# A change to a kernel

A Trainium2 kernel in raw Bass. Each change is traced through the code before it is run; then its result is given, and at the end why.

## The inputs

From the reference program:

~~~python
kernel_name = 'mk_xattn_ffn_d1_seqx_r8_c3c947'
~~~

The reference program's inputs, by name, type and shape:

~~~text
x: float32 [16, 128, 256]
ctx_2048: float32 [16, 128, 256]
L0_xattn_time_decay: float32 [256]
L0_xattn_time_first: float32 [256]
L0_ffn_W1: float32 [1024, 256]
L0_ffn_W2: float32 [256, 1024]
~~~

## The kernel

This version passes the check below. Lines that stand in the diff are not repeated here, as marked.

~~~python
from contextlib import ExitStack
import concourse.bass as bass
from concourse import mybir
P = 128
EPS = 1e-5
Q_SCALE = 0.1
Q_MAX = 32767.0
Q_MIN = -32768.0
ALU = mybir.AluOpType
ACT = mybir.ActivationFunctionType
F32 = mybir.dt.float32
I16 = mybir.dt.int16
U16 = mybir.dt.uint16
I32 = mybir.dt.int32
F16 = mybir.dt.float16
BF16 = mybir.dt.bfloat16
Z_SCALE = 2048.0
A_SCALE = 16.0
AX_X = mybir.AxisListType.X
def build_wkv_ffn(nc, x, ctx_v, time_decay, time_first, w1, w2, out):
    NB, T, C = x.shape
    F = w1.shape[0]
    CH = C // P
    FT = F // P
    SIZES = (2, 4, 4, 4, 2)
    G = len(SIZES)
    STARTS = [sum(SIZES[:g]) for g in range(G)]
# ... lines 28 to 38 stand in the diff
        return tile[:, 0:2 * SIZES[g] * T]
    def as_steps(view):
        return view.rearrange("p (a b t) -> p a b t", a=2, t=T)
    AT = dict(turn_y=0, turn_z=4, turn_second=1, turn_first=6,
# ... lines 43 to 55 stand in the diff
        def psum(name, shape):
            return ctx.enter_context(nc.psum_tensor(name, shape, F32))
        def sem(name):
            return ctx.enter_context(nc.semaphore(name))
        ident = sb("ident", [P, P])
        xs = sb("xs", [P, NB, C])
        ev_nat = sb("ev_nat", [P, NB, C])
        e_nat = sb("e_nat", [P, NB, C])
        w1_nat = sb("w1_nat", [P, FT, C])
        w2_nat = sb("w2_nat", [P, CH, F])
        w1T = sb("w1T", [P, CH, F])
        w2T = sb("w2T", [P, FT, C])
        w1Tb = sb("w1Tb", [P, CH, F], BF16)
        w2Tb = sb("w2Tb", [P, FT, C], BF16)
        low_bits = sb("low_bits", [P, 2])
        ones = sb("ones", [P, P])
        n_inexact = sb("n_inexact", [P, 1])
        inexact = sb("inexact", [1, 1], I32)
        out_scale = sb("out_scale", [P, 1])
        par = sb("par", [P, 2, CH])
        par_t = sb("par_t", [P, 3, CH])
        decay = sb("decay", [P, CH])
        em = sb("em", [P, CH])
        eu = sb("eu", [P, CH])
        keep = sb("keep", [P, 2 * GT])
        decay_row = sb("decay_row", [P, CH, 2 * GT])
        minus_half = sb("minus_half", [P, GB])
        st1 = sb("st1", [P, NB, 6])
        mv1 = sb("mv1", [P, NB, 2])
        ve1 = sb("ve1", [P, NB])
        rstd1 = sb("rstd1", [P, NB])
        nmr1 = sb("nmr1", [P, NB])
        st2 = sb("st2", [P, NB, 6])
        mv2 = sb("mv2", [P, NB, 2])
        ve2 = sb("ve2", [P, NB])
# ... lines 91 to 99 stand in the diff
        z = sb("z", [P, GB, C])
# ... lines 101 to 110 stand in the diff
        ps_h = psum("ps_h", [P, 2, GT])
        ps_o = psum("ps_o", [P, GB, C])
        x_in = [sem(f"x_in{g}") for g in range(G)]
        v_in = [sem(f"v_in{g}") for g in range(G)]
        par_in = sem("par_in")
        w1_in = sem("w1_in")
        w2_in = sem("w2_in")
        out_done = [sem(f"out_done{p}") for p in range(2)]
        consts_filled = sem("consts_filled")
        ident_ready = sem("ident_ready")
        keep_ready = sem("keep_ready")
        par_steps = sem("par_steps")
        signs_ready = sem("signs_ready")
        coeffs_ready = sem("coeffs_ready")
        decay_ready = sem("decay_ready")
        stats1 = sem("stats1")
        aggr1 = sem("aggr1")
        var1_ready = sem("var1_ready")
        rstd1_ready = sem("rstd1_ready")
        nmr1_ready = sem("nmr1_ready")
        e_ready = sem("e_ready")
        ev_ready = sem("ev_ready")
        wkv_turned = sem("wkv_turned")
        scanned = sem("scanned")
        ee_ready = sem("ee_ready")
# ... lines 136 to 141 stand in the diff
        x1_ready = sem("x1_ready")
        stats2 = sem("stats2")
        aggr2 = sem("aggr2")
        var2_ready = sem("var2_ready")
        rstd2_ready = sem("rstd2_ready")
        z_ready = sem("z_ready")
        z_turned = sem("z_turned")
        zT_ready = sem("zT_ready")
        w_turned = sem("w_turned")
        w_copied = sem("w_copied")
        w_rounded = sem("w_rounded")
        bits_ready = sem("bits_ready")
        bits_summed = sem("bits_summed")
        inexact_ready = sem("inexact_ready")
        zT_hi_ready = sem("zT_hi_ready")
        zT_lo_ready = sem("zT_lo_ready")
        hi_by_pool = sem("hi_by_pool")
# ... lines 159 to 169 stand in the diff
        ps_free = [ps_h[:, 0, :], ps_h[:, 1, :],
                   ps_o[:, 0:2, :].rearrange("p b c -> p (b c)"), ps_o[:, 2:4, :].rearrange("p b c -> p (b c)")]
        def weight_step(n):
            if n < 4:
                h, q = n // 2, n % 2
                src = [w1_nat[:, 4 * q + i, h * P:(h + 1) * P] for i in range(4)]
                return src, w1T[:, h, 4 * q * P:(4 * q + 4) * P]
            m = n - 4
            src = [w2_nat[:, d, (2 * m + i) * P:(2 * m + i + 1) * P] for i in range(2) for d in range(CH)]
            return src, w2T[:, 2 * m:2 * m + 2, :].rearrange("p f c -> p (f c)")
        block = ctx.enter_context(nc.Block())
        @block.sync
        def _(sp):
            for g in range(G):
                b = batches(g)
                sp.dma_start(xs[:, b, :], x[b].rearrange("b t c -> t b c")).then_inc(x_in[g], 16)
                if g == 0:
                    sp.dma_start(par[:, 0, :], time_decay.rearrange("(h p) -> p h", p=P),
                                 allow_slow_non_contiguous=True).then_inc(par_in, 16)
                    sp.dma_start(par[:, 1, :], time_first.rearrange("(h p) -> p h", p=P),
                                 allow_slow_non_contiguous=True).then_inc(par_in, 16)
                sp.dma_start(ev_nat[:, b, :], ctx_v[b].rearrange("b t c -> t b c")).then_inc(v_in[g], 16)
                if g == 1:
                    sp.dma_start(w1_nat[:], w1.rearrange("(f p) c -> p f c", p=P)).then_inc(w1_in, 16)
                    sp.dma_start(w2_nat[:], w2.rearrange("(d p) f -> p d f", p=P)).then_inc(w2_in, 16)
            for g in range(G):
                sp.wait_ge(sum_ready, g + 1)
                sp.dma_start(out[batches(g)].rearrange("b t c -> t b c"),
                             out_sb[:, g % 2, 0:SIZES[g]]).then_inc(out_done[g % 2], 16)
            for p in range(2):
                sp.wait_ge(out_done[p], 16 * len(range(p, G, 2)))
        @block.gpsimd
        def _(pool):
            PL.memset(ident[:], 0.0).then_inc(consts_filled, 1)
            PL.memset(minus_half[:], -0.5).then_inc(consts_filled, 1)
            PL.memset(keep[:], 1.0).then_inc(consts_filled, 1)
            PL.memset(ones[:], 1.0).then_inc(consts_filled, 1)
            pool.wait_ge(consts_filled, 4)
            PL.memset(keep[:].rearrange("p (n t) -> p n t", t=T)[:, :, 0:1], 0.0).then_inc(keep_ready, 1)
            PL.affine_select(out=ident[:], in_=ident[:], compare_op=ALU.not_equal, fill=1.0, base=0,
                             pattern=[[-1, P]], channel_multiplier=1).then_inc(ident_ready, 1)
            def root1(g):
                pool.wait_ge(var1_ready, g + 1)
                PL.tensor_tensor(rstd1[:, batches(g)], ve1[:, batches(g)], minus_half[:, 0:SIZES[g]],
                                 ALU.pow).then_inc(rstd1_ready, 1)
            def times_v(g):
                b = batches(g)
                pool.wait_ge(e_ready, g + 1)
                pool.wait_ge(v_in[g], 16)
                PL.tensor_tensor(ev_nat[:, b, :], e_nat[:, b, :], ev_nat[:, b, :], ALU.mult).then_inc(ev_ready, 1)
            def root2(g):
# ... lines 221 to 245 stand in the diff
            times_v(1)
# ... lines 247 to 269 stand in the diff
                a.wait_ge(signs_ready, 3)
                S.activation(par_t[:, 0, :], par_t[:, 0, :], ACT.Exp).then_inc(par_steps, 1)
                a.wait_ge(par_steps, 1)
                S.activation(decay[:], par_t[:, 0, :], ACT.Exp, scale=-1.0).then_inc(coeffs_ready, 1)
                S.activation(em[:], par_t[:, 1, :], ACT.Exp, scale=-1.0).then_inc(coeffs_ready, 1)
                S.activation(eu[:], par_t[:, 2, :], ACT.Exp).then_inc(coeffs_ready, 1)
            def exp_k(g):
                a.wait_ge(nmr1_ready, g + 1)
                for b in range(STARTS[g], STARTS[g] + SIZES[g]):
                    last = S.activation(e_nat[:, b, :], xs[:, b, :], ACT.Exp,
                                        scale=rstd1[:, b:b + 1], bias=nmr1[:, b:b + 1])
                last.then_inc(e_ready, 1)
            def scaled_copy(g, h):
                a.wait_ge(scanned, CH * g + h + 1)
                if g == 0 and h == 0:
                    a.wait_ge(coeffs_ready, 3)
                if g >= 1:
                    a.wait_ge(numden_ready, CH * (g - 1) + h + 1)
                S.activation(pair(ee[h], g), pair(wkv_banks(g, h), g), ACT.Copy,
# ... lines 289 to 299 stand in the diff
            def copy_z(g):
                a.wait_ge(z_turned, g + 1)
                if g >= 2:
                    a.wait_ge(h_ready, FT * (g - 1))
                S.activation(pair(zT[g % 2], g), pair(ps_yz, g), ACT.Copy,
# ... lines 305 to 353 stand in the diff
                        if f == AT["scale_second"]:
                            scaled_copy(g + 2, 1)
                        if f == AT["guess"]:
                            S.preload_act_table_set("natural_log_exp_and_others")
# ... lines 358 to 364 stand in the diff
                v.wait_ge(source_ready, source_count)
                for b in range(STARTS[g], STARTS[g] + SIZES[g]):
                    last = V.bn_stats(st[:, b, :], xs[:, b, :])
                last.then_inc(stats, 1)
                v.wait_ge(stats, g + 1)
                for b in range(STARTS[g], STARTS[g] + SIZES[g]):
                    last = V.bn_aggr(mv[:, b, :], st[:, b, :])
                last.then_inc(aggr, 1)
                v.wait_ge(aggr, g + 1)
                V.tensor_scalar(ve[:, batches(g)], mv[:, batches(g), 1], EPS, None,
                                ALU.add).then_inc(var_ready, 1)
            def statistics1(g):
                statistics(g, x_in[g], 16, st1, mv1, ve1, stats1, aggr1, var1_ready)
            def statistics2(g):
                statistics(g, x1_ready, g + 1, st2, mv2, ve2, stats2, aggr2, var2_ready)
            def shift1(g):
                b = batches(g)
                v.wait_ge(rstd1_ready, g + 1)
                V.scalar_tensor_tensor(out=nmr1[:, b], in0=mv1[:, b, 0], scalar=-1.0, in1=rstd1[:, b],
                                       op0=ALU.mult, op1=ALU.mult).then_inc(nmr1_ready, 1)
            def signs():
                v.wait_ge(par_in, 32)
                V.tensor_scalar(par_t[:, 0, :], par[:, 0, :], 30.0, None, ALU.min).then_inc(signs_ready, 1)
                V.tensor_scalar(par_t[:, 1, :], par[:, 1, :], 0.0, None, ALU.max).then_inc(signs_ready, 1)
                V.tensor_scalar(par_t[:, 2, :], par[:, 1, :], 0.0, None, ALU.min).then_inc(signs_ready, 1)
            def decay_rows():
                v.wait_ge(keep_ready, 1)
                v.wait_ge(coeffs_ready, 3)
                for h in range(CH):
# ... lines 394 to 405 stand in the diff
                v.wait_ge(inexact_ready, 1)
                V.tensor_copy(inexact[:], n_inexact[0:1, :]).then_inc(inexact_ready, 1)
                V.tensor_scalar(out_scale[:], n_inexact[:], 0.0, 1.0 - 1.0 / A_SCALE,
                                ALU.is_gt, ALU.mult).then_inc(inexact_ready, 1)
                v.wait_ge(inexact_ready, 3)
                V.tensor_scalar(out_scale[:], out_scale[:], 1.0 / A_SCALE, None,
                                ALU.add).then_inc(inexact_ready, 1)
                v.wait_ge(inexact_ready, 4)
            def scan(g, h):
                v.wait_ge(wkv_turned, CH * g + h + 1)
                V.tensor_tensor_scan(pair(state[h], g), pair(decay_row[:, h, :], g),
                                     pair(wkv_banks(g, h), g), 0.0,
                                     ALU.mult, ALU.add).then_inc(scanned, 1)
# ... lines 419 to 448 stand in the diff
                V.tensor_tensor(own, own, pair(ps_yz, g), ALU.subtract).then_inc(x1_ready, 1)
            def normalise2(g):
                v.wait_ge(rstd2_ready, g + 1)
                if g >= 1:
                    v.wait_ge(z_turned, g)
                for i in range(SIZES[g]):
                    b = STARTS[g] + i
                    last = V.tensor_scalar(z[:, i, :], xs[:, b, :], mv2[:, b, 0:1], rstd2[:, b:b + 1],
                                           ALU.subtract, ALU.mult)
                last.then_inc(z_ready, 1)
            def z_low(g):
                v.wait_ge(zT_hi_ready, g + 1)
                if g >= 2:
# ... lines 462 to 492 stand in the diff
                if g >= 2:
                    v.wait_ge(out_done[g % 2], 16 * (g // 2))
                V.scalar_tensor_tensor(out=out_sb[:, g % 2, 0:SIZES[g]].rearrange("p b c -> p (b c)"),
                                       in0=ps_o[:, 0:SIZES[g]].rearrange("p b c -> p (b c)"),
                                       scalar=out_scale[:],
                                       in1=xs[:, batches(g), :].rearrange("p b c -> p (b c)"),
                                       op0=ALU.mult, op1=ALU.add).then_inc(sum_ready, 1)
            signs()
            statistics1(0)
            shift1(0)
            statistics1(1)
            decay_rows()
            shift1(1)
            scan(0, 0)
            scan(0, 1)
            combine(0, 0)
            combine(0, 1)
            statistics1(2)
            shift1(2)
            scan(1, 0)
            newton_step(0)
            divide(0)
            statistics1(3)
            shift1(3)
            combine(1, 0)
            add_attention(0)
            statistics2(0)
            scan(1, 1)
            statistics1(4)
# ... lines 522 to 528 stand in the diff
            divide(1)
# ... lines 530 to 542 stand in the diff
                        if f == AT["add_attention"]:
                            add_attention(g + 1)
                            statistics2(g + 1)
                        if f == AT["normalise"]:
                            normalise2(g + 1)
                        if f == AT["z_low"]:
                            z_low(g + 1)
                    if g + 2 < G:
                        if f == AT["combine_first"]:
                            combine(g + 2, 0)
                        if f == AT["scan_second"]:
                            scan(g + 2, 1)
                        if f == AT["combine_second"]:
                            combine(g + 2, 1)
                        if f == AT["newton"]:
                            newton_step(g + 2)
                        if f == AT["divide"]:
# ... lines 560 to 569 stand in the diff
            def turn_wkv(g, h):
                u = CH * g + h
                if u >= 2:
                    pe.wait_ge(scanned, u if u > 2 else 1)
                    pe.wait_ge(ee_ready, u if u > 2 else 1)
                pe.wait_ge(ev_ready, g + 1)
                to = as_steps(pair(wkv_banks(g, h), g))
                for a, src in enumerate((ev_nat, e_nat)):
                    for i in range(SIZES[g]):
                        last = PE.transpose(to[:, a, i, :], src[:, STARTS[g] + i, h * P:(h + 1) * P],
                                            ident[:])
                last.then_inc(wkv_turned, 1)
            def turn_weights(n):
                if n == 0:
                    pe.wait_ge(w1_in, 16)
                if n == 4:
                    pe.wait_ge(w2_in, 16)
                if n >= 4:
                    pe.wait_ge(w_copied, n - 3)
                for i, src in enumerate(weight_step(n)[0]):
                    last = PE.transpose(ps_free[n % 4][:, i * P:(i + 1) * P], src, ident[:])
                last.then_inc(w_turned, 1)
            def turn_y(g):
                pe.wait_ge(y_ready, g + 1)
                if g >= 1:
                    pe.wait_ge(zT_ready, g)
                y = as_steps(pair(y_neg, g))
                for i in range(SIZES[g]):
                    for h in range(CH):
                        to = i * C + h * P
                        last = PE.transpose(ps_yz[:, to:to + P], y[:, h, i, :], ident[:])
                last.then_inc(y_turned, 1)
            def turn_z(g):
                pe.wait_ge(x1_ready, g + 1)
                pe.wait_ge(z_ready, g + 1)
                to = as_steps(pair(ps_yz, g))
                for h in range(CH):
                    for i in range(SIZES[g]):
                        last = PE.transpose(to[:, h, i, :], z[:, i, h * P:(h + 1) * P], ident[:])
                last.then_inc(z_turned, 1)
            def ask_weights():
                pe.wait_ge(w_copied, 8)
                pe.wait_ge(bits_ready, 2)
                PE.matmul(ps_free[0][:, 0:2], ones[:], low_bits[:], start=True,
                          stop=True).then_inc(bits_summed, 1)
                pe.wait_ge(w_rounded, 2)
                pe.wait_ge(inexact_ready, 2)
                return pe.value_load(inexact[0:1, 0:1])
            def hidden(g, f, split):
                n = FT * g + f
# ... lines 620 to 629 stand in the diff
                    gt = SIZES[g] * T
                    last = PE.matmul(ps_h[:, n % 2, 0:gt], weights[:, h, f * P:(f + 1) * P],
                                     part[g % 2][:, h * gt:(h + 1) * gt],
                                     start=(k == 0), stop=(k == len(products) - 1))
                last.then_inc(h_ready, 1)
            def project(g, f, split):
# ... lines 636 to 646 stand in the diff
                last.then_inc(act_used, 1)
            def feed_forward(split):
                for g in range(G):
                    for f in range(FT):
                        hidden(g, f, split)
                        if g + 1 < G:
                            if f == AT["turn_y"]:
                                turn_y(g + 1)
                            if f == AT["turn_z"]:
                                turn_z(g + 1)
                        if g + 2 < G and f == AT["turn_second"]:
                            turn_wkv(g + 2, 1)
                        if g + 3 < G and f == AT["turn_first"]:
                            turn_wkv(g + 3, 0)
                        if n_of(g, f) >= LAG:
                            project(*before(g, f, LAG), split)
                for f in range(FT - LAG, FT):
                    project(G - 1, f, split)
# ... lines 665 to 679 stand in the diff
            with pe.If(changed):
                feed_forward(split=False)
            with pe.Else():
                feed_forward(split=True)
_INS = ["x", "ctx_2048", "L0_xattn_time_decay", "L0_xattn_time_first", "L0_ffn_W1", "L0_ffn_W2"]
def kernel(**inputs):
    import numpy as _np
    import concourse.bacc as _bacc
    from concourse import mybir as _mybir
    from concourse.bass_utils import run_bass_kernel_spmd as _run
    nc = _bacc.Bacc("TRN2", target_bir_lowering=False, num_devices=1)
    arrays, args = {}, []
    for name in _INS:
        a = _np.ascontiguousarray(inputs[name])
        arrays[f"in_{name}"] = a
        args.append(nc.dram_tensor(f"in_{name}", a.shape, _mybir.dt.from_np(a.dtype), kind="ExternalInput").ap())
    shape = arrays["in_x"].shape
    args.append(nc.dram_tensor("out_dram", shape, _mybir.dt.float32, kind="ExternalOutput").ap())
    build_wkv_ffn(nc, *args)
    r = _run(nc, [arrays], core_ids=[0])
    return r.results[0]["out_dram"]
~~~

## The check

Each version is built for the chip and then run in the instruction-level simulator with its race detector on. The run must end, and the outputs must be finite and agree with the reference within bounds. A version can fail by a data race, a semaphore race, a deadlock, NaN or inf, wrong values, a read of memory that it has not written, or a refusal by the build. The simulator fills memory that was never written with NaN and refuses most reads of bytes that still belong to an earlier tile.

## Change 1, to the kernel above

~~~diff
--- before.py
+++ after.py
@@ -28,11 +28,14 @@
     GB = max(SIZES)
     GT = GB * T
     assert T == P and GT == 512 and CH == 2 and w2.shape == (C, F) and sum(SIZES) == NB
-    A_BUF = 7
-    Q_BUF = 4
+    A_BUF = 4
+    Q_BUF = 3
+    PAIRS = FT // 2
+    GELU_LAG = 1
+    HIGH_LAG = 2
+    LOW_LAG = 3
     LAG = 5
-    POOL_HIGH = (0, 1, 2, 3, 4, 5, 6, 7)
-    ACT_QUANT = (0, 1, 2, 3, 4, 5, 6, 7)
+    POOL_HIGH = (0, 1, 2, 3)
     def batches(g):
         return slice(STARTS[g], STARTS[g] + SIZES[g])
     def pair(tile, g):
@@ -43,13 +46,17 @@
               add_attention=1, normalise=3, z_low=7, combine_first=2, scan_second=2, combine_second=4,
               newton=6, divide=7, scan_first=7,
               scale_first=0, scale_second=3, guess=5, copy_z=5,
-              root=2, z_high=6)
+              root=2, product=6, z_high=6)
     def n_of(g, f):
         return FT * g + f
     def before(g, f, k):
         return (FT * g + f - k) // FT, (FT * g + f - k) % FT
-    def done_by(owned, n):
-        return sum(m % FT in owned for m in range(n + 1))
+    def pair_at(g, f, lag):
+        n = FT * g + f - lag
+        return (n // FT, n % FT // 2) if 0 <= n < FT * G and n % 2 else None
+    def done_by(owned, m):
+        return sum(i % PAIRS in owned for i in range(m + 1))
+    TAIL = max(GELU_LAG, HIGH_LAG, LOW_LAG) + 1
     with ExitStack() as ctx:
         def sb(name, shape, dt=F32):
             return ctx.enter_context(nc.sbuf_tensor(name, shape, dt))
@@ -91,9 +98,7 @@
         rstd2 = sb("rstd2", [P, NB])
         state = [sb(f"state{h}", [P, 2 * GT]) for h in range(CH)]
         ee = [sb(f"ee{h}", [P, 2 * GT]) for h in range(CH)]
-        num = sb("num", [P, CH * GT])
-        den = sb("den", [P, CH * GT])
-        log_den = sb("log_den", [P, CH * GT])
+        numden = sb("numden", [P, CH, 2 * GT])
         rden = sb("rden", [P, CH * GT])
         newton = sb("newton", [P, CH * GT])
         y_neg = sb("y_neg", [P, CH * GT])
@@ -101,10 +106,10 @@
         zT = [sb(f"zT{p}", [P, CH * GT]) for p in range(2)]
         zT_hi = [sb(f"zT_hi{p}", [P, CH * GT], F16) for p in range(2)]
         zT_lo = [sb(f"zT_lo{p}", [P, CH * GT], F16) for p in range(2)]
-        hq = sb("hq", [P, Q_BUF, GT], I16)
-        act = sb("act", [P, A_BUF, GT])
-        act_hi = sb("act_hi", [P, A_BUF, GT], F16)
-        act_lo = sb("act_lo", [P, A_BUF, GT], F16)
+        hq = sb("hq", [P, Q_BUF, 2 * GT], I16)
+        act = sb("act", [P, A_BUF, 2 * GT])
+        act_hi = sb("act_hi", [P, A_BUF, 2 * GT], F16)
+        act_lo = sb("act_lo", [P, A_BUF, 2 * GT], F16)
         out_sb = sb("out_sb", [P, 2, GB, C])
         ps_wkv = psum("ps_wkv", [P, 2 * GT])
         ps_yz = psum("ps_yz", [P, 2 * GT])
@@ -136,6 +141,7 @@
         numden_ready = sem("numden_ready")
         log_ready = sem("log_ready")
         rden_ready = sem("rden_ready")
+        product_ready = sem("product_ready")
         newton_ready = sem("newton_ready")
         y_ready = sem("y_ready")
         y_turned = sem("y_turned")
@@ -159,11 +165,16 @@
         hi_by_dve = sem("hi_by_dve")
         act_lo_ready = sem("act_lo_ready")
         h_ready = sem("h_ready")
-        hq_by_dve = sem("hq_by_dve")
-        hq_by_act = sem("hq_by_act")
+        hq_ready = sem("hq_ready")
         act_ready = sem("act_ready")
         act_used = sem("act_used")
         sum_ready = sem("sum_ready")
+        def halves(tile, g):
+            return pair(tile, g).rearrange("p (h n) -> p h n", h=CH)
+        def nums(g):
+            return numden[:, :, 0:SIZES[g] * T]
+        def dens(g):
+            return numden[:, :, SIZES[g] * T:2 * SIZES[g] * T]
         def wkv_banks(g, h):
             return ps_yz if (g, h) == (0, 1) else ps_wkv
         V, S, PL, PE = nc.vector, nc.scalar, nc.gpsimd, nc.tensor
@@ -221,25 +232,28 @@
                 pool.wait_ge(var2_ready, g + 1)
                 PL.tensor_tensor(rstd2[:, batches(g)], ve2[:, batches(g)], minus_half[:, 0:SIZES[g]],
                                  ALU.pow).then_inc(rstd2_ready, 1)
-            def round_weights():
-                pool.wait_ge(w_copied, 4)
-                PL.tensor_scalar(w1Tb[:], w1T[:], 1.0, 1.0, ALU.mult, ALU.mult).then_inc(w_rounded, 1)
-                pool.wait_ge(w_copied, 8)
-                PL.tensor_scalar(w2Tb[:], w2T[:], 1.0, 1.0, ALU.mult, ALU.mult).then_inc(w_rounded, 1)
+            def round_weights(k):
+                full, rounded = ((w1T, w1Tb), (w2T, w2Tb))[k]
+                pool.wait_ge(w_copied, 4 * (k + 1))
+                PL.tensor_scalar(rounded[:], full[:], 1.0, 1.0, ALU.mult, ALU.mult).then_inc(w_rounded, 1)
             def z_high(g):
                 pool.wait_ge(zT_ready, g + 1)
                 if g >= 2:
                     pool.wait_ge(h_ready, FT * (g - 1))
                 PL.tensor_scalar(pair(zT_hi[g % 2], g), pair(zT[g % 2], g), 1.0, 1.0,
                                  ALU.mult, ALU.mult).then_inc(zT_hi_ready, 1)
-            def high_part(g, f):
-                n = FT * g + f
-                pool.wait_ge(act_ready, n + 1)
-                if n >= A_BUF:
-                    pool.wait_ge(act_used, n - A_BUF + 1)
-                t = slice(0, SIZES[g] * T)
-                PL.tensor_scalar(act_hi[:, n % A_BUF, t], act[:, n % A_BUF, t], A_SCALE, 1.0,
+            def high_part(g, k):
+                m = PAIRS * g + k
+                pool.wait_ge(act_ready, m + 1)
+                if m >= A_BUF:
+                    pool.wait_ge(act_used, 2 * (m - A_BUF + 1))
+                PL.tensor_scalar(pair(act_hi[:, m % A_BUF], g), pair(act[:, m % A_BUF], g), A_SCALE, 1.0,
                                  ALU.mult, ALU.mult).then_inc(hi_by_pool, 1)
+            def newton_product(g):
+                pool.wait_ge(rden_ready, g + 1)
+                if g >= 1:
+                    pool.wait_ge(y_ready, g)
+                PL.tensor_tensor(halves(newton, g), dens(g), halves(rden, g), ALU.mult).then_inc(product_ready, 1)
             root1(0)
             times_v(0)
             root1(1)
@@ -247,23 +261,31 @@
             root1(2)
             root1(3)
             times_v(2)
+            newton_product(0)
             root2(0)
             root1(4)
+            newton_product(1)
             z_high(0)
-            round_weights()
+            round_weights(0)
+            round_weights(1)
             times_v(3)
             for g in range(G):
                 for f in range(FT):
                     if f == AT["root"] and g + 1 < G:
                         root2(g + 1)
-                    if n_of(g, f) >= 1 and (f - 1) % FT in POOL_HIGH:
-                        high_part(*before(g, f, 1))
+                    at = pair_at(g, f, HIGH_LAG)
+                    if at and at[1] in POOL_HIGH:
+                        high_part(*at)
+                    if f == AT["product"] and g + 2 < G:
+                        newton_product(g + 2)
                     if f == AT["z_high"] and g + 1 < G:
                         z_high(g + 1)
                     if f == 6 and g == 0:
                         times_v(4)
-            if FT - 1 in POOL_HIGH:
-                high_part(G - 1, FT - 1)
+            for f in range(FT, FT + TAIL):
+                at = pair_at(G - 1, f, HIGH_LAG)
+                if at and at[1] in POOL_HIGH:
+                    high_part(*at)
         @block.scalar
         def _(a):
             def coefficients():
@@ -289,11 +311,11 @@
                              scale=eu[:, h:h + 1]).then_inc(ee_ready, 1)
             def reciprocal_guess(g):
                 a.wait_ge(numden_ready, CH * (g + 1))
-                S.activation(pair(log_den, g), pair(den, g), ACT.Ln).then_inc(log_ready, 1)
+                if g >= 1:
+                    a.wait_ge(newton_ready, g)
+                S.activation(halves(rden, g), dens(g), ACT.Ln).then_inc(log_ready, 1)
                 a.wait_ge(log_ready, g + 1)
-                if g >= 1:
-                    a.wait_ge(newton_ready, 2 * g)
-                S.activation(pair(rden, g), pair(log_den, g), ACT.Exp, scale=-1.0).then_inc(rden_ready, 1)
+                S.activation(pair(rden, g), pair(rden, g), ACT.Exp, scale=-1.0).then_inc(rden_ready, 1)
             def weights(n):
                 a.wait_ge(w_turned, n + 1)
                 S.activation(weight_step(n)[1], ps_free[n % 4], ACT.Copy).then_inc(w_copied, 1)
@@ -305,49 +327,48 @@
                              scale=Z_SCALE).then_inc(zT_ready, 1)
             def quantise(g, f):
                 n = FT * g + f
+                m = n // 2
                 a.wait_ge(h_ready, n + 1)
-                if n >= Q_BUF:
-                    a.wait_ge(act_ready, n - Q_BUF + 1)
-                t = slice(0, SIZES[g] * T)
-                S.activation(hq[:, n % Q_BUF, t], ps_h[:, n % 2, t], ACT.Identity,
-                             scale=1.0 / (Q_SCALE * Z_SCALE)).then_inc(hq_by_act, 1)
-            def gelu(g, f):
-                n = FT * g + f
-                if f in ACT_QUANT:
-                    a.wait_ge(hq_by_act, done_by(ACT_QUANT, n))
-                else:
-                    a.wait_ge(hq_by_dve, n + 1 - done_by(ACT_QUANT, n))
-                if n >= A_BUF:
-                    a.wait_ge(act_used, n - A_BUF + 1)
-                t = slice(0, SIZES[g] * T)
-                S.activation(act[:, n % A_BUF, t], hq[:, n % Q_BUF, t], ACT.Gelu_apprx_tanh,
-                             scale=Q_SCALE).then_inc(act_ready, 1)
+                if m >= Q_BUF and n % 2 == 0:
+                    a.wait_ge(act_ready, m - Q_BUF + 1)
+                gt = SIZES[g] * T
+                S.activation(hq[:, m % Q_BUF, n % 2 * gt:(n % 2 + 1) * gt], ps_h[:, n % 2, 0:gt],
+                             ACT.Identity, scale=1.0 / (Q_SCALE * Z_SCALE)).then_inc(hq_ready, 1)
+            def gelu(g, k):
+                m = PAIRS * g + k
+                a.wait_ge(hq_ready, 2 * (m + 1))
+                if m >= A_BUF:
+                    a.wait_ge(act_used, 2 * (m - A_BUF + 1))
+                S.activation(pair(act[:, m % A_BUF], g), pair(hq[:, m % Q_BUF], g),
+                             ACT.Gelu_apprx_tanh, scale=Q_SCALE).then_inc(act_ready, 1)
             S.preload_act_table_set("natural_log_exp_and_others")
             coefficients()
             exp_k(0)
             exp_k(1)
             scaled_copy(0, 0)
             scaled_copy(0, 1)
-            for n in range(2):
-                weights(n)
+            weights(0)
+            weights(1)
             reciprocal_guess(0)
             exp_k(2)
             scaled_copy(1, 0)
-            for n in range(2, 5):
-                weights(n)
+            weights(2)
+            weights(3)
+            weights(4)
             exp_k(3)
-            for n in range(5, 8):
-                weights(n)
+            weights(5)
+            weights(6)
+            weights(7)
             copy_z(0)
             scaled_copy(1, 1)
             reciprocal_guess(1)
             exp_k(4)
             for g in range(G):
                 for f in range(FT):
-                    if n_of(g, f) >= 1:
-                        gelu(*before(g, f, 1))
-                    if f in ACT_QUANT:
-                        quantise(g, f)
+                    at = pair_at(g, f, GELU_LAG)
+                    if at:
+                        gelu(*at)
+                    quantise(g, f)
                     if g + 2 < G:
                         if f == AT["scale_first"]:
                             scaled_copy(g + 2, 0)
@@ -358,7 +379,10 @@
                             reciprocal_guess(g + 2)
                     if g + 1 < G and f == AT["copy_z"]:
                         copy_z(g + 1)
-            gelu(G - 1, FT - 1)
+            for f in range(FT, FT + TAIL):
+                at = pair_at(G - 1, f, GELU_LAG)
+                if at:
+                    gelu(*at)
         @block.vector
         def _(v):
             def statistics(g, source_ready, source_count, st, mv, ve, stats, aggr, var_ready):
@@ -394,12 +418,11 @@
                     V.tensor_scalar(decay_row[:, h, :], keep[:], decay[:, h:h + 1], None,
                                     ALU.mult).then_inc(decay_ready, 1)
                 v.wait_ge(decay_ready, 2)
-            def look_at_weights():
-                for k, (w, arrived) in enumerate(((w1_nat, w1_in), (w2_nat, w2_in))):
-                    v.wait_ge(arrived, 16)
-                    halves = w[:].rearrange("p a b -> p (a b)").bitcast(U16).rearrange("p (n e) -> p n e", e=2)
-                    V.tensor_reduce(low_bits[:, k:k + 1], halves[:, :, 0], AX_X,
-                                    ALU.max).then_inc(bits_ready, 1)
+            def look_at_weights(k):
+                w, arrived = ((w1_nat, w1_in), (w2_nat, w2_in))[k]
+                v.wait_ge(arrived, 16)
+                halves = w[:].rearrange("p a b -> p (a b)").bitcast(U16).rearrange("p (n e) -> p n e", e=2)
+                V.tensor_reduce(low_bits[:, k:k + 1], halves[:, :, 0], AX_X, ALU.max).then_inc(bits_ready, 1)
             def judge_weights():
                 v.wait_ge(bits_summed, 1)
                 V.tensor_reduce(n_inexact[:], ps_free[0][:, 0:2], AX_X, ALU.add).then_inc(inexact_ready, 1)
@@ -419,30 +442,23 @@
             def combine(g, h):
                 v.wait_ge(scanned, CH * g + h + 1)
                 v.wait_ge(ee_ready, CH * g + h + 1)
-                past, own = as_steps(pair(state[h], g)), as_steps(pair(ee[h], g))
-                for a, t in enumerate((num, den)):
-                    to = as_steps(pair(t, g))[:, h]
-                    V.scalar_tensor_tensor(out=to[:, :, 1:T], in0=past[:, a, :, 0:T - 1],
-                                           scalar=em[:, h:h + 1], in1=own[:, a, :, 1:T],
-                                           op0=ALU.mult, op1=ALU.add)
-                    last = V.scalar_tensor_tensor(out=to[:, :, 0], in0=past[:, a, :, 0],
-                                                  scalar=em[:, h:h + 1], in1=own[:, a, :, 0],
-                                                  op0=ALU.mult, op1=ALU.add)
-                last.then_inc(numden_ready, 1)
+                past, own = pair(state[h], g), pair(ee[h], g)
+                to = pair(numden[:, h], g)
+                past, own, to = (x.rearrange("p (n t) -> p n t", t=T) for x in (past, own, to))
+                V.scalar_tensor_tensor(out=to[:, :, 1:T], in0=past[:, :, 0:T - 1], scalar=em[:, h:h + 1],
+                                       in1=own[:, :, 1:T], op0=ALU.mult, op1=ALU.add)
+                V.scalar_tensor_tensor(out=to[:, :, 0], in0=past[:, :, 0], scalar=em[:, h:h + 1],
+                                       in1=own[:, :, 0], op0=ALU.mult, op1=ALU.add).then_inc(numden_ready, 1)
             def newton_step(g):
-                v.wait_ge(rden_ready, g + 1)
-                V.tensor_tensor(pair(newton, g), pair(den, g), pair(rden, g),
-                                ALU.mult).then_inc(newton_ready, 1)
-                v.wait_ge(newton_ready, 2 * g + 1)
+                v.wait_ge(product_ready, g + 1)
                 V.scalar_tensor_tensor(out=pair(newton, g), in0=pair(newton, g), scalar=2.0,
                                        in1=pair(rden, g), op0=ALU.subtract,
                                        op1=ALU.mult).then_inc(newton_ready, 1)
             def divide(g):
-                v.wait_ge(newton_ready, 2 * g + 2)
+                v.wait_ge(newton_ready, g + 1)
                 if g >= 1:
                     v.wait_ge(y_turned, g)
-                V.tensor_tensor(pair(y_neg, g), pair(num, g), pair(newton, g),
-                                ALU.mult).then_inc(y_ready, 1)
+                V.tensor_tensor(halves(y_neg, g), nums(g), halves(newton, g), ALU.mult).then_inc(y_ready, 1)
             def add_attention(g):
                 own = xs[:, batches(g), :].rearrange("p b c -> p (b c)")
                 v.wait_ge(y_turned, g + 1)
@@ -462,31 +478,21 @@
                     v.wait_ge(h_ready, FT * (g - 1))
                 V.tensor_tensor(pair(zT_lo[g % 2], g), pair(zT[g % 2], g), pair(zT_hi[g % 2], g),
                                 ALU.subtract).then_inc(zT_lo_ready, 1)
-            def quantise(g, f):
-                n = FT * g + f
-                v.wait_ge(h_ready, n + 1)
-                if n >= Q_BUF:
-                    v.wait_ge(act_ready, n - Q_BUF + 1)
-                t = slice(0, SIZES[g] * T)
-                V.tensor_scalar(hq[:, n % Q_BUF, t], ps_h[:, n % 2, t], 1.0 / (Q_SCALE * Z_SCALE), None,
-                                ALU.mult).then_inc(hq_by_dve, 1)
-            def high_part(g, f):
-                n = FT * g + f
-                v.wait_ge(act_ready, n + 1)
-                if n >= A_BUF:
-                    v.wait_ge(act_used, n - A_BUF + 1)
-                t = slice(0, SIZES[g] * T)
-                V.tensor_scalar(act_hi[:, n % A_BUF, t], act[:, n % A_BUF, t], A_SCALE, None,
+            def high_part(g, k):
+                m = PAIRS * g + k
+                v.wait_ge(act_ready, m + 1)
+                if m >= A_BUF:
+                    v.wait_ge(act_used, 2 * (m - A_BUF + 1))
+                V.tensor_scalar(pair(act_hi[:, m % A_BUF], g), pair(act[:, m % A_BUF], g), A_SCALE, None,
                                 ALU.mult).then_inc(hi_by_dve, 1)
-            def low_part(g, f):
-                n = FT * g + f
-                if f in POOL_HIGH:
-                    v.wait_ge(hi_by_pool, done_by(POOL_HIGH, n))
+            def low_part(g, k):
+                m = PAIRS * g + k
+                if k in POOL_HIGH:
+                    v.wait_ge(hi_by_pool, done_by(POOL_HIGH, m))
                 else:
-                    v.wait_ge(hi_by_dve, n + 1 - done_by(POOL_HIGH, n))
-                t = slice(0, SIZES[g] * T)
-                V.scalar_tensor_tensor(out=act_lo[:, n % A_BUF, t], in0=act[:, n % A_BUF, t],
-                                       scalar=A_SCALE, in1=act_hi[:, n % A_BUF, t], op0=ALU.mult,
+                    v.wait_ge(hi_by_dve, m + 1 - done_by(POOL_HIGH, m))
+                V.scalar_tensor_tensor(out=pair(act_lo[:, m % A_BUF], g), in0=pair(act[:, m % A_BUF], g),
+                                       scalar=A_SCALE, in1=pair(act_hi[:, m % A_BUF], g), op0=ALU.mult,
                                        op1=ALU.subtract).then_inc(act_lo_ready, 1)
             def add_ffn(g):
                 v.wait_ge(act_used, FT * (g + 1))
@@ -522,7 +528,8 @@
             shift1(4)
             normalise2(0)
             combine(1, 1)
-            look_at_weights()
+            look_at_weights(0)
+            look_at_weights(1)
             z_low(0)
             judge_weights()
             newton_step(1)
@@ -530,13 +537,11 @@
             scan(2, 0)
             for g in range(G):
                 for f in range(FT):
-                    if n_of(g, f) >= 2:
-                        gb, fb = before(g, f, 2)
-                        if fb not in POOL_HIGH:
-                            high_part(gb, fb)
-                        low_part(gb, fb)
-                    if f not in ACT_QUANT:
-                        quantise(g, f)
+                    at = pair_at(g, f, LOW_LAG)
+                    if at:
+                        if at[1] not in POOL_HIGH:
+                            high_part(*at)
+                        low_part(*at)
                     if f == LAG and g >= 1:
                         add_ffn(g - 1)
                     if g + 1 < G:
@@ -560,10 +565,12 @@
                             divide(g + 2)
                     if g + 3 < G and f == AT["scan_first"]:
                         scan(g + 3, 0)
-            for f in (FT - 2, FT - 1):
-                if f not in POOL_HIGH:
-                    high_part(G - 1, f)
-                low_part(G - 1, f)
+            for f in range(FT, FT + TAIL):
+                at = pair_at(G - 1, f, LOW_LAG)
+                if at:
+                    if at[1] not in POOL_HIGH:
+                        high_part(*at)
+                    low_part(*at)
             add_ffn(G - 1)
         @block.tensor
         def _(pe):
@@ -620,10 +627,7 @@
                 if f == 0:
                     pe.wait_ge(zT_lo_ready, g + 1)
                 if n >= 2:
-                    if (n - 2) % FT in ACT_QUANT:
-                        pe.wait_ge(hq_by_act, done_by(ACT_QUANT, n - 2))
-                    else:
-                        pe.wait_ge(hq_by_dve, n - 1 - done_by(ACT_QUANT, n - 2))
+                    pe.wait_ge(hq_ready, n - 1)
                 weights, parts = (w1Tb, (zT_hi, zT_lo)) if split else (w1T, (zT,))
                 products = [(h, part) for h in range(CH) for part in parts]
                 for k, (h, part) in enumerate(products):
@@ -636,11 +640,13 @@
                 n = FT * g + f
                 if f == 0 and g >= 1:
                     pe.wait_ge(sum_ready, g)
-                pe.wait_ge(act_lo_ready, n + 1)
+                m, gt = n // 2, SIZES[g] * T
+                pe.wait_ge(act_lo_ready, m + 1)
                 weights, parts = (w2Tb, (act_hi, act_lo)) if split else (w2T, (act,))
                 for i in range(SIZES[g]):
                     for part in parts:
-                        last = PE.matmul(ps_o[:, i, :], part[:, n % A_BUF, i * T:(i + 1) * T],
+                        last = PE.matmul(ps_o[:, i, :],
+                                         part[:, m % A_BUF, n % 2 * gt + i * T:n % 2 * gt + (i + 1) * T],
                                          weights[:, f, :],
                                          start=(f == 0 and i % 2 == 0 and part is parts[0]),
                                          stop=(f == FT - 1), skip_group_check=True)
@@ -665,15 +671,17 @@
             pe.wait_ge(ident_ready, 1)
             turn_wkv(0, 0)
             turn_wkv(0, 1)
-            for n in range(2):
-                turn_weights(n)
+            turn_weights(0)
+            turn_weights(1)
             turn_wkv(1, 0)
-            for n in range(2, 4):
-                turn_weights(n)
+            turn_weights(2)
+            turn_weights(3)
             turn_y(0)
             turn_wkv(1, 1)
-            for n in range(4, 8):
-                turn_weights(n)
+            turn_weights(4)
+            turn_weights(5)
+            turn_weights(6)
+            turn_weights(7)
             turn_z(0)
             turn_wkv(2, 0)
             changed = ask_weights()
~~~

### Trace

1. The diff in order.
 - Constants: A_BUF 4, Q_BUF 3 (now pairs), lags 1, 2, 3, POOL_HIGH (0..3), AT "product", `pair_at`, `done_by`, TAIL.
 - SBUF: `num`, `den`, `log_den` go; `numden` comes; `hq`, `act`, `act_hi`, `act_lo` are widened to 2*GT.
 - Semaphores: `product_ready` added, `hq_by_*` merged into `hq_ready`; views `halves`, `nums`, `dens`.
 - Pool: `round_weights(k)`, pairwise `high_part`, new `newton_product`, new prologue order.
 - ACT: Ln into `rden`, Exp in place; pairwise `quantise` and `gelu`.
 - DVE: `look_at_weights(k)`, `combine`, `newton_step`, `divide`, the low and high parts, the tail.
 - PE: the `hq_ready` wait, `project` slot indices, unrolled weight turns.

2. Space. With NB=16, C=256, F=1024, bytes per partition are:
 - `ident` and `ones` 1024; `xs`, `ev_nat`, `e_nat` 49152; the four fp32 weight tiles 32768; the two BF16 tiles 8192; `keep` and `decay_row` 12288.
 - `state` and `ee` 16384; `numden` 8192; `rden`, `newton`, `y_neg`, `z` 16384; `zT` 8192; `zT_hi` and `zT_lo` 8192.
 - `hq` 6144; `act` 16384; `act_hi` and `act_lo` 16384; `out_sb` 8192; the small tiles about 1444.

 The total is about 209316. The Trainium skill's SBUF page gives about 208 KiB usable, which is 212992. The tiles fit with about 3.6 KiB left, more than 32-byte padding of nineteen small tiles would take. PSUM is unchanged.

3. `combine` and `numden`. `pair(numden[:, h], g)` is 2*gt wide: num in the first gt columns, den in the next. For g=0, gt=256, so `nums` is 0:256 and `dens` 256:512 of each h; for g=1 they are 0:512 and 512:1024. The view "p (n t)" has n=2*SIZES[g], matching `state` and `ee`. Does `combine(1, 0)` overwrite `dens(0)` before Pool reads it? DVE order puts `newton_step(0)`, with `v.wait_ge(product_ready, g + 1)`, ahead of `combine(1, 0)`. Pool's read is therefore covered. `divide(0)` reads `nums` earlier on the DVE queue, and `statistics1(3)`, between the two, waits on `stats` and `aggr` for DVE instructions after `divide(0)`, which covers that read.

4. `rden` in place. Ln of g waits `newton_ready, g`; `newton_step(g-1)` increments it once after reading `rden`, and that step waited for the product. Exp waits `log_ready, g + 1`. `newton_product(g)` waits `y_ready, g`, which covers `divide(g-1)` reading `newton`. Data order holds. The Pool product has SBUF operands only, so it touches no PSUM.

5. Pairs in the main loop. `pair_at` gives gelu pair m at step 2m+2, high at 2m+3, low at 2m+4; `project` of n=2m comes at step 2m+5 and waits `act_lo_ready, m + 1`.
 - First trip: pair 0 has gelu at step 2 after `hq_ready` 2.
 - Middle, m=4: gelu waits `act_used` 2, which projects of n=0 and n=1 give at steps 5 and 6, against gelu at step 10.
 - Last, m=19: n=39; gelu falls at tail step f=8, high at f=9, low at f=10, and TAIL=4 reaches f=11.
 - `quantise` at m=3 waits `act_ready` 1, freeing slot 0.
 - `hidden` n waits `hq_ready, n - 1`, which is the quantise of n-2 on the same PSUM slot.

 These counts agree.

6. Moving the Newton product to Pool adds a DVE wait on Pool, so the prologue queues need tracing. Can Pool reach `newton_product(0)`? The Pool queue prints:
 `root1(0)`, `times_v(0)`, `root1(1)`, `times_v(1)`, `root1(2)`, `root1(3)`, `times_v(2)`, `newton_product(0)`.
 Each entry waits in the queue: `root1(g)` has `pool.wait_ge(var1_ready, g + 1)`, so `root1(3)` needs `var1_ready` 4.

7. Who increments `var1_ready`? Only `statistics1(g)` on DVE, through `statistics`, whose last instruction ends `.then_inc(var_ready, 1)`, once per group. Value 4 therefore needs `statistics1(3)`. The DVE queue prints:
 `statistics1(2)`, `shift1(2)`, `scan(1, 0)`, `newton_step(0)`, `divide(0)`, `statistics1(3)`.
 No diff hunk touches those lines; the neighbouring hunks end with `add_ffn` and resume after `statistics1(4)`.

8. Values at that point. `statistics1(0)`, `(1)` and `(2)` bring `var1_ready` to 3, so `root1(2)` passes and `root1(3)` stands at its wait. DVE passes `shift1(2)` (`rstd1_ready` 3) and `scan(1, 0)`, then reaches `newton_step(0)`, which now begins with `v.wait_ge(product_ready, g + 1)`, value 1. The only increment of `product_ready` is in `newton_product`, whose first call stands behind `root1(3)` in the Pool queue.

9. Could another engine break the ring? Neither `var1_ready` nor `product_ready` is incremented elsewhere. A blocked wait holds its engine's later instructions: each engine has one in-order instruction stream, as the Trainium skill says of the ScalarE, VectorE and GpSimdE queues, which are strict FIFO. Pool waits for `statistics1(3)`, DVE for `newton_product(0)`. Before the change `newton_step(0)` waited only on `rden_ready` from ACT, which depends on `combine(0, 1)` and not on `root1(3)`, so the ring is new and does not depend on timing.

10. Does the run get that far? `reciprocal_guess(0)` on ACT needs `numden_ready` 2 and two weight copies, with nothing from Pool beyond `times_v(0)` and `root1(1)`; it completes or not without touching the ring. Work up to there carries ordinary waits, and steps 3 and 4 left no unordered access in it.

11. Weighing: the slot counts, the in-place reciprocal and the space total close. The one fault is the Pool and DVE ring between `root1(3)` and `newton_step(0)`, certain on every schedule and early in the prologue. The forecast is a hang.

Verdict before the run: it deadlocks (chance of passing: 3 in 100).

### Result

The version deadlocked.

~~~text
DeadlockException: Deadlock detected!
simulate(): machine quiescent with 35 timeline(s) still parked — deadlock:
  core 0 I-102: parked on SemWait { wait: SyncWait { sync_type: semaphore, id: 124, ant_name: Some("var1_ready"), wait_mode: sem_ge_imm, wait_value: Some(4), wait_reg: None }, receive_overhead_ns: 35 }
  core 0 I-254: parked on SemWait { wait: SyncWait { sync_type: semaphore, id: 147, ant_name: Some("w_turned"), wait_mode: sem_ge_imm, wait_value: Some(5), wait_reg: None }, receive_overhead_ns: 8 }
  core 0 I-543: parked on SemWait { wait: SyncWait { sync_type: semaphore, id: 135, ant_name: Some("product_ready"), wait_mode: sem_ge_imm, wait_value: Some(1), wait_reg: None }, receive_overhead_ns: 7 }
[cut]
~~~

## Trying a fix

Steps 6 to 9 found it: `var1_ready` wanting 4 is Pool's `root1(3)`, `product_ready` wanting 1 is DVE's `newton_step(0)`, and `w_turned` wanting 5 is ACT, held downstream. The added `newton_product(0)` must precede `root1(3)` and follow `root1(2)`, which `shift1(2)` needs. The message is cut.

~~~diff
--- before.py
+++ after.py
@@ -260,7 +260,7 @@
             times_v(1)
             root1(2)
+            newton_product(0)
             root1(3)
             times_v(2)
-            newton_product(0)
             root2(0)
             root1(4)
~~~

`newton_product(0)` now needs only `rden_ready` 1, which follows `combine(0, 1)` and two weight copies, so DVE reaches `statistics1(3)` and `root1(3)` passes. `newton_product(1)` follows `root1(4)`, whose statistics precede `newton_step(1)`; its `rden_ready` 2 follows `combine(1, 1)`, ahead of `z_low(0)`. The main loop's waits point to earlier steps or to entries ahead in the same step. No buffer or count changes. The remaining risk is a race that the hang hid. Chance of passing: 92 in 100.

The patched version passed the check.

The pass confirms that the new Pool order ends the hang without a race or wrong values; the patched version was not run on a chip. It cures the fault and gives up no part of the change, since `root1(3)` could not pass before `newton_step(0)` anyway. The cause's "must precede `root1(3)` and follow `root1(2)`" is half false: `reciprocal_guess(0)` needs nothing from `root1(2)`, so a place just before it would also do.

## Why change 1 failed

A wait placed ahead of the instruction that would satisfy it, through another engine, never ends; this follows from the code and the strict FIFO queues of VectorE and GpSimdE, which the Trainium skill states. Before the change DVE made the product itself inside `newton_step`, so no Pool instruction stood between `reciprocal_guess(0)` and `newton_step(0)`. A chip would hang too by this order; not run.

The trace in hindsight. The forecast was right, and by the real cause: steps 6 to 8 found the ring and step 9 closed it.

Step 9 says `newton_step(0)` "waited only on `rden_ready` from ACT"; its second instruction also waited on DVE's own `newton_ready`, `2 * g + 1`, that is 1.

Step 10 says "nothing from Pool beyond `times_v(0)` and `root1(1)`"; the path also needs `root1(0)`, `keep_ready` and `ident_ready`. All stand earlier in the Pool queue, so its conclusion holds.

The space sum recounts to 209316 bytes. The patched version's pass settles, for the simulator, the doubts over space, pair slots and the in-place reciprocal. No second fault showed.

To carry over. When work moves from one engine to another behind a new semaphore, place the moved call in the new engine's queue and check that no wait ahead of it or in it needs, directly or through a third engine, something the consuming engine issues only after its own new wait.
